# A change to a kernel

A Trainium2 kernel in Tile. Each change is traced through the code before it is run; then its result is given, and at the end why.

## The reference

~~~python
import numpy as np
import jax
import jax.numpy as jnp
def _softmax(x, axis=-1):
    return jax.nn.softmax(x, axis=axis)
def _gelu(x):
    return jax.nn.gelu(x, approximate=True)
def _silu(x):
    return jax.nn.silu(x)
def _sigmoid(x):
    return jax.nn.sigmoid(x)
def _layernorm(x, axis=-1, eps=1e-5):
    m = jnp.mean(x, axis=axis, keepdims=True)
    v = jnp.var(x, axis=axis, keepdims=True)
    return (x - m) / jnp.sqrt(v + eps)
def _scatter_add(tgt, idx, src, axis=0):
    return tgt.at[idx].add(src)
def _segment_sum(src, seg, n):
    return jax.ops.segment_sum(src, seg, n)
kernel_name = 'mk_conv_preact_d2_conv_nchw256_d268d0'
def setup_inputs(seed: int = 0):
    np.random.seed(seed)
    _w = jnp.asarray
    def _rec_inputs():
        import jax
        import jax.numpy as jnp
        _gk = jax.random.key(seed)
        x = 7.22e-05 + 1 * jax.random.normal(jax.random.fold_in(_gk, 1), (32, 256, 32, 32), jnp.float32)
        return x
    x = _rec_inputs()
    def _L0_conv_setup():
        import jax, jax.numpy as jnp
        import numpy as np
        EXP_BITS = 5
        MAN_BITS = 10
        STRIDE = 1
        PAD = 1
        def float_quantize(x, exp_bits=EXP_BITS, man=MAN_BITS):
            emax = 2 ** (exp_bits - 1) - 1
            emin = 1 - emax
            ax = jnp.abs(x)
            e = jnp.floor(jnp.log2(jnp.where(ax > 0, ax, 1.0)))
            e = jnp.clip(e, emin, emax)
            scale = jnp.exp2(e - man)
            q = jnp.round(x / scale) * scale
            maxval = (2.0 - 2.0 ** (-man)) * 2.0 ** emax
            q = jnp.clip(q, -maxval, maxval)
            return jnp.where(ax > 0, q, jnp.zeros_like(x))
        def quant_gemm(a, b):
            return float_quantize(float_quantize(a) @ float_quantize(b))
        def _unfold(x, kh, kw):
            p = jax.lax.conv_general_dilated_patches(x, (kh, kw), (STRIDE, STRIDE), [(PAD, PAD), (PAD, PAD)])
            B, CK, Ho, Wo = p.shape
            a = p.reshape(B, CK, Ho * Wo).transpose(0, 2, 1)
            return (a, Ho, Wo)
        key = jax.random.key(seed)
        k1, k2, k3 = jax.random.split(key, 3)
        B, C, H, W = (32, 256, 32, 32)
        O, K = (256, 3)
        fan_in = C * K * K
        bound = 1.0 / np.sqrt(fan_in)
        x = jax.random.normal(k1, (B, C, H, W), dtype=jnp.float32)
        weight = jax.random.uniform(k2, (O, C, K, K), dtype=jnp.float32, minval=-bound, maxval=bound)
        bias = jax.random.uniform(k3, (O,), dtype=jnp.float32, minval=-bound, maxval=bound)
        return {'x': x, 'weight': weight, 'bias': bias}
    _L0_conv_all = _L0_conv_setup()
    _L0_conv_in = {k: v for k, v in _L0_conv_all.items() if k in ('weight', 'bias', )}
    del _L0_conv_all
    def _L1_conv_setup():
        import jax, jax.numpy as jnp
        import numpy as np
        K = 7
        PAD = 3
        G = 16
        GC = 16
        BN_EPS = 1e-05
        key = jax.random.key(seed)
        ks = jax.random.split(key, 6)
        C = 256
        Cr = C // 4
        O2 = K * K * G
        x = jax.random.normal(ks[0], (4, C, 56, 56), dtype=jnp.float32)
        w1 = jax.random.normal(ks[1], (Cr, C), dtype=jnp.float32) * (1.0 / np.sqrt(C))
        bn_gamma = jnp.ones((Cr,), dtype=jnp.float32)
        bn_beta = jnp.zeros((Cr,), dtype=jnp.float32)
        bn_mean = jax.random.normal(ks[2], (Cr,), dtype=jnp.float32) * 0.1
        bn_var = jax.random.uniform(ks[3], (Cr,), dtype=jnp.float32, minval=0.5, maxval=1.5)
        w2 = jax.random.normal(ks[4], (O2, Cr), dtype=jnp.float32) * (1.0 / np.sqrt(Cr))
        b2 = jnp.zeros((O2,), dtype=jnp.float32)
        return {'x': x, 'w1': w1, 'bn_gamma': bn_gamma, 'bn_beta': bn_beta, 'bn_mean': bn_mean, 'bn_var': bn_var, 'w2': w2, 'b2': b2}
    _L1_conv_all = _L1_conv_setup()
    _L1_conv_in = {k: v for k, v in _L1_conv_all.items() if k in ('w1', 'bn_gamma', 'bn_beta', 'bn_mean', 'bn_var', 'w2', 'b2', )}
    del _L1_conv_all
    return {
        "x": x,
        "L0_conv_weight": _L0_conv_in["weight"],
        "L0_conv_bias": _L0_conv_in["bias"],
        "L1_conv_w1": _L1_conv_in["w1"],
        "L1_conv_bn_gamma": _L1_conv_in["bn_gamma"],
        "L1_conv_bn_beta": _L1_conv_in["bn_beta"],
        "L1_conv_bn_mean": _L1_conv_in["bn_mean"],
        "L1_conv_bn_var": _L1_conv_in["bn_var"],
        "L1_conv_w2": _L1_conv_in["w2"],
        "L1_conv_b2": _L1_conv_in["b2"],
    }
def reference(x, L0_conv_weight, L0_conv_bias, L1_conv_w1, L1_conv_bn_gamma, L1_conv_bn_beta, L1_conv_bn_mean, L1_conv_bn_var, L1_conv_w2, L1_conv_b2):
    import jax
    import jax.numpy as jnp
    def _L0_conv_ref(x, weight, bias):
        import jax, jax.numpy as jnp
        import numpy as np
        EXP_BITS = 5
        MAN_BITS = 10
        STRIDE = 1
        PAD = 1
        def float_quantize(x, exp_bits=EXP_BITS, man=MAN_BITS):
            emax = 2 ** (exp_bits - 1) - 1
            emin = 1 - emax
            ax = jnp.abs(x)
            e = jnp.floor(jnp.log2(jnp.where(ax > 0, ax, 1.0)))
            e = jnp.clip(e, emin, emax)
            scale = jnp.exp2(e - man)
            q = jnp.round(x / scale) * scale
            maxval = (2.0 - 2.0 ** (-man)) * 2.0 ** emax
            q = jnp.clip(q, -maxval, maxval)
            return jnp.where(ax > 0, q, jnp.zeros_like(x))
        def quant_gemm(a, b):
            return float_quantize(float_quantize(a) @ float_quantize(b))
        def _unfold(x, kh, kw):
            p = jax.lax.conv_general_dilated_patches(x, (kh, kw), (STRIDE, STRIDE), [(PAD, PAD), (PAD, PAD)])
            B, CK, Ho, Wo = p.shape
            a = p.reshape(B, CK, Ho * Wo).transpose(0, 2, 1)
            return (a, Ho, Wo)
        B = x.shape[0]
        O, C, kh, kw = weight.shape
        a, Ho, Wo = _unfold(x, kh, kw)
        a2 = a.reshape(B * Ho * Wo, C * kh * kw)
        w2 = weight.reshape(O, -1)
        out = quant_gemm(a2, w2.T) + bias[None, :]
        out = out.reshape(B, Ho * Wo, O).transpose(0, 2, 1)
        return out.reshape(B, O, Ho, Wo)
    def _L1_conv_ref(x, w1, bn_gamma, bn_beta, bn_mean, bn_var, w2, b2):
        import jax, jax.numpy as jnp
        import numpy as np
        K = 7
        PAD = 3
        G = 16
        GC = 16
        BN_EPS = 1e-05
        b, C, H, W = x.shape
        y = jnp.einsum('oc,bchw->bohw', w1, x)
        scale = bn_gamma * jax.lax.rsqrt(bn_var + BN_EPS)
        y = jax.nn.relu(y * scale[None, :, None, None] + (bn_beta - bn_mean * scale)[None, :, None, None])
        w = jnp.einsum('oc,bchw->bohw', w2, y) + b2[None, :, None, None]
        w = w.reshape(b, G, K * K, H, W)
        xp = jnp.pad(x, ((0, 0), (0, 0), (PAD, PAD), (PAD, PAD)))
        patches = jnp.stack([xp[:, :, i:i + H, j:j + W] for i in range(K) for j in range(K)], axis=2)
        patches = patches.reshape(b, G, GC, K * K, H, W)
        out = jnp.einsum('bgkhw,bgckhw->bgchw', w, patches)
        return out.reshape(b, C, H, W)
    def _gn(v, G=32, eps=1e-5):
        B_, C_, H_, W_ = v.shape
        g = v.reshape(B_, G, C_ // G, H_, W_)
        m = jnp.mean(g, axis=(2, 3, 4), keepdims=True)
        s = jnp.var(g, axis=(2, 3, 4), keepdims=True)
        return ((g - m) / jnp.sqrt(s + eps)).reshape(v.shape)
    def _ln_c(v, eps=1e-6):
        m = jnp.mean(v, axis=1, keepdims=True)
        s = jnp.var(v, axis=1, keepdims=True)
        return (v - m) / jnp.sqrt(s + eps)
    def _ln_t(v, eps=1e-5):
        m = jnp.mean(v, axis=-1, keepdims=True)
        s = jnp.var(v, axis=-1, keepdims=True)
        return (v - m) / jnp.sqrt(s + eps)
    def _to_tokens(v):
        B_, C_, H_, W_ = v.shape
        return v.reshape(B_, C_, H_ * W_).transpose(0, 2, 1)
    def _from_tokens(t, like):
        B_, C_, H_, W_ = like.shape
        return t.transpose(0, 2, 1).reshape(B_, C_, H_, W_)
    x = x + _L0_conv_ref(_gn(x), L0_conv_weight, L0_conv_bias)
    x = x + _L1_conv_ref(_gn(x), L1_conv_w1, L1_conv_bn_gamma, L1_conv_bn_beta, L1_conv_bn_mean, L1_conv_bn_var, L1_conv_w2, L1_conv_b2)
    return x
~~~

## The kernel

This version passes the check below.

~~~python
from contextlib import ExitStack
import concourse.bass as bass
import concourse.tile as tile
from concourse import mybir
from concourse.masks import make_identity
from concourse._compat import with_exitstack
F16 = mybir.dt.float16
F32 = mybir.dt.float32
AF = mybir.ActivationFunctionType
ALU = mybir.AluOpType
P = 128
B, C, H, W = 32, 256, 32, 32
N = H * W
NT = 512
RT = NT // W
CH = C // P
K0, PAD0 = 3, 1
H0 = H + 2 * PAD0
K1, PAD1 = 7, 3
H1 = H + 2 * PAD1
TAPS = K1 * K1
CR = 64
G = 16
PE_EVERY = 4
GC = C // G
GN = 8
GN_EPS = 1e-5
BN_EPS = 1e-5
F16_MAX = 65504.0
@with_exitstack
def tile_quant_conv_then_involution(
    ctx: ExitStack,
    tc: tile.TileContext,
    x: bass.AP,
    w0: bass.AP,
    bias0: bass.AP,
    w1: bass.AP,
    bn_gamma: bass.AP,
    bn_beta: bass.AP,
    bn_mean: bass.AP,
    bn_var: bass.AP,
    w2: bass.AP,
    b2: bass.AP,
    out: bass.AP,
):
    nc = tc.nc
    PSUM = bass.MemoryType.PSUM
    const = ctx.enter_context(tc.tile_pool(name="const", bufs=1))
    xpool = ctx.enter_context(tc.tile_pool(name="xpool", bufs=3))
    x1pool = ctx.enter_context(tc.tile_pool(name="x1pool", bufs=2))
    small = ctx.enter_context(tc.tile_pool(name="small", bufs=2))
    prodp = ctx.enter_context(tc.tile_pool(name="prodp", bufs=6))
    work = ctx.enter_context(tc.tile_pool(name="work", bufs=2))
    ps_w = ctx.enter_context(tc.tile_pool(name="ps_w", bufs=2, space=PSUM))
    ps_acc = ctx.enter_context(tc.tile_pool(name="ps_acc", bufs=1, space=PSUM))
    ps_m = ctx.enter_context(tc.tile_pool(name="ps_m", bufs=2, space=PSUM))
    def load_x(b):
        xt = xpool.tile([P, CH, N], F32, tag="x", name=f"x_{b}")
        nc.sync.dma_start(xt, x[b].rearrange("(h p) n -> p h n", p=P))
        return xt
    def rsqrt(v, shape, tag):
        s = small.tile(shape, F32, tag=f"{tag}_s", name=f"{tag}_s")
        nc.scalar.activation(s, v, AF.Sqrt)
        r = small.tile(shape, F32, tag=f"{tag}_r", name=f"{tag}_r")
        nc.vector.reciprocal(r, s)
        t = small.tile(shape, F32, tag=f"{tag}_t", name=f"{tag}_t")
        nc.vector.tensor_mul(t, r, r)
        nc.vector.tensor_mul(t, t, v)
        nc.vector.tensor_scalar(t, t, -0.5, 1.5, ALU.mult, ALU.add)
        o = small.tile(shape, F32, tag=f"{tag}_o", name=f"{tag}_o")
        nc.vector.tensor_mul(o, r, t)
        return o
    x_tiles = {b: load_x(b) for b in range(2)}
    avg = const.tile([P, P], F32, name="avg")
    nc.gpsimd.memset(avg, 1.0 / GN)
    avg_g = avg.rearrange("p (g r) -> p g r", r=GN)
    for base, mult, step in ((0, 1, -GN), (GN - 1, -1, GN)):
        nc.gpsimd.affine_select(
            out=avg_g,
            in_=avg_g,
            compare_op=ALU.is_ge,
            fill=0.0,
            base=base,
            pattern=[[step, P // GN], [0, GN]],
            channel_multiplier=mult,
        )
    ident = const.tile([P, P], F32, name="ident")
    make_identity(nc, ident)
    xq_pad = [const.tile([P, CH, H0, H0], F16, name=f"xq_{i}") for i in range(2)]
    xn_pad = [const.tile([P, CH, H1, H1], F32, name=f"xn_{i}") for i in range(2)]
    for t in (*xq_pad, *xn_pad):
        nc.gpsimd.memset(t, 0.0)
    wq = const.tile([P, CH, K0 * K0, C], F16, name="wq")
    w2x = const.tile([P, TAPS, G, GC], F32, name="w2x")
    with tc.tile_pool(name="stage", bufs=2) as stage:
        for kh in range(CH):
            wf = stage.tile([P, K0 * K0, C], F32, tag="wf", name=f"wf_{kh}")
            nc.scalar.dma_start(wf, w0[kh * P : (kh + 1) * P])
            nc.vector.tensor_scalar(wq[:, kh], wf, F16_MAX, -F16_MAX, ALU.min, ALU.max)
        w2s = stage.tile([P, TAPS, G], F32, tag="w2s", name="w2s", bufs=1)
        for r in range(2):
            nc.scalar.dma_start(w2s[r * CR : (r + 1) * CR], w2)
        nc.gpsimd.tensor_copy(
            w2x.rearrange("p k g c -> p (k g) c"),
            w2s.rearrange("p k g -> p (k g)").unsqueeze(2).to_broadcast([P, TAPS * G, GC]),
        )
    bias_sb = const.tile([P, CH], F32, name="bias_sb")
    nc.sync.dma_start(bias_sb, bias0.rearrange("(h p) -> p h", p=P))
    w1_sb = const.tile([P, CH, CR], F32, name="w1_sb")
    nc.sync.dma_start(w1_sb, w1.rearrange("(h p) o -> p h o", p=P))
    b2_sb = const.tile([P, CH, TAPS], F32, name="b2_sb")
    for g in range(G):
        h, r = divmod(g * GC, P)
        nc.sync.dma_start(b2_sb[r : r + GC, h, :], b2[g].partition_broadcast(GC))
    bn = const.tile([P, 4], F32, name="bn")
    for i, v in enumerate((bn_gamma, bn_beta, bn_mean, bn_var)):
        for r in range(2):
            nc.scalar.dma_start(bn[r * CR : (r + 1) * CR, i : i + 1], v.unsqueeze(1))
    bn_ve = const.tile([P, 1], F32, name="bn_ve")
    nc.vector.tensor_scalar(bn_ve, bn[:, 3:4], BN_EPS, None, ALU.add)
    bn_r = rsqrt(bn_ve, [P, 1], "bn")
    bn_scale = const.tile([P, 1], F32, name="bn_scale")
    nc.vector.tensor_mul(bn_scale, bn[:, 0:1], bn_r)
    bn_shift = const.tile([P, 1], F32, name="bn_shift")
    nc.vector.tensor_mul(bn_shift, bn[:, 2:3], bn_scale)
    nc.vector.tensor_sub(bn_shift, bn[:, 1:2], bn_shift)
    def group_norm(src, dst, pad):
        st = small.tile([P, CH, N // NT, 6], F32, tag="st", name="st")
        mv = small.tile([P, CH, 2], F32, tag="mv", name="mv")
        for h in range(CH):
            for s in range(N // NT):
                nc.vector.bn_stats(st[:, h, s, :], src[:, h, s * NT : (s + 1) * NT])
            nc.vector.bn_aggr(mv[:, h, :], st[:, h].rearrange("p s k -> p (s k)"))
            yield
        pm = ps_m.tile([P, NT], F32, tag="m", name="pm")
        nc.tensor.matmul(pm[:, :CH], avg, mv[:, :, 0], start=True, stop=True)
        mean = small.tile([P, CH], F32, tag="mean", name="mean")
        nc.vector.tensor_copy(mean, pm[:, :CH])
        yield
        d = small.tile([P, CH], F32, tag="d", name="d")
        nc.vector.tensor_sub(d, mv[:, :, 0], mean)
        nc.vector.tensor_mul(d, d, d)
        nc.vector.tensor_add(d, d, mv[:, :, 1])
        pv = ps_m.tile([P, NT], F32, tag="m", name="pv")
        nc.tensor.matmul(pv[:, :CH], avg, d, start=True, stop=True)
        yield
        ve = small.tile([P, CH], F32, tag="ve", name="ve")
        nc.vector.tensor_scalar(ve, pv[:, :CH], GN_EPS, None, ALU.add)
        rstd = rsqrt(ve, [P, CH], "gn")
        yield
        for h in range(CH):
            nc.vector.tensor_scalar(
                dst[:, h, pad : pad + H, pad : pad + W],
                src[:, h].rearrange("p (r c) -> p r c", c=W),
                mean[:, h : h + 1],
                rstd[:, h : h + 1],
                ALU.subtract,
                ALU.mult,
            )
        yield
    def front(b, state):
        xt = x_tiles.pop(b)
        xq, xn = xq_pad[b % 2], xn_pad[b % 2]
        yield from group_norm(xt, xq, PAD0)
        x1 = x1pool.tile([P, CH, N], F32, tag="x1", name=f"x1_{b}")
        for nt in range(N // NT):
            for mh in range(CH):
                pc = ps_m.tile([P, NT], F32, tag="m", name="pc")
                n = 0
                for kh in range(CH):
                    for i in range(K0):
                        for j in range(K0):
                            nc.tensor.matmul(
                                pc,
                                wq[:, kh, i * K0 + j, mh * P : (mh + 1) * P],
                                xq[:, kh, nt * RT + i : nt * RT + i + RT, j : j + W],
                                start=n == 0,
                                stop=n == CH * K0 * K0 - 1,
                            )
                            n += 1
                        yield
                q = work.tile([P, NT], F16, tag="q", name="q")
                nc.vector.tensor_scalar(q, pc, F16_MAX, -F16_MAX, ALU.min, ALU.max)
                cols = slice(nt * NT, (nt + 1) * NT)
                nc.vector.scalar_tensor_tensor(
                    x1[:, mh, cols], q, bias_sb[:, mh : mh + 1], xt[:, mh, cols], ALU.add, ALU.add
                )
                yield
        yield from group_norm(x1, xn, PAD1)
        py = ps_m.tile([P, NT], F32, tag="m", name="py")
        for nt in range(N // NT):
            r0 = PAD1 + nt * RT
            for kh in range(CH):
                nc.tensor.matmul(
                    py[nt * CR : (nt + 1) * CR, :],
                    w1_sb[:, kh, :],
                    xn[:, kh, r0 : r0 + RT, PAD1 : PAD1 + W],
                    start=kh == 0,
                    stop=kh == CH - 1,
                )
        y = work.tile([P, NT], F32, tag="y", name=f"y_{b}")
        nc.scalar.activation(y, py, AF.Relu, bias=bn_shift, scale=bn_scale)
        state[b] = (x1, xn, y)
        yield
    def involution(b, x1, xn, y, step):
        assert (TAPS - 1) % PE_EVERY == 0 and PE_EVERY > 1
        ot = work.tile([P, CH, N], F32, tag="ot", name=f"ot_{b}")
        for h in range(CH):
            acc = ps_acc.tile([P, N], F32, tag="acc", name="acc")
            accg = work.tile([P, N], F32, tag="accg", name="accg")
            for k in range(TAPS):
                i, j = divmod(k, K1)
                pw = ps_w.tile([P, N], F32, tag="pw", name="pw")
                for nt in range(N // NT):
                    rows = slice(nt * CR, (nt + 1) * CR)
                    nc.tensor.matmul(
                        pw[:, nt * NT : (nt + 1) * NT],
                        w2x[rows, k, h * P // GC : (h + 1) * P // GC, :].rearrange("p g c -> p (g c)"),
                        y[rows, :],
                        start=True,
                        stop=True,
                    )
                prod = accg if k == 1 else prodp.tile([P, N], F32, tag="prod", name="prod")
                nc.vector.scalar_tensor_tensor(
                    prod.rearrange("p (r c) -> p r c", c=W),
                    pw.rearrange("p (r c) -> p r c", c=W),
                    b2_sb[:, h, k : k + 1],
                    xn[:, h, i : i + H, j : j + W],
                    ALU.add,
                    ALU.mult,
                )
                if k % PE_EVERY == 0:
                    for nt in range(N // NT):
                        cols = slice(nt * NT, (nt + 1) * NT)
                        nc.tensor.matmul(acc[:, cols], ident, prod[:, cols], start=k == 0, stop=k == TAPS - 1)
                elif k > 1:
                    nc.gpsimd.tensor_tensor(accg, accg, prod, ALU.add)
                step()
            nc.vector.tensor_tensor(ot[:, h], acc, accg, ALU.add)
            nc.gpsimd.tensor_tensor(ot[:, h], ot[:, h], x1[:, h], ALU.add)
        nc.scalar.dma_start(out[b].rearrange("(h p) n -> p h n", p=P), ot)
    state = {}
    for _ in front(0, state):
        pass
    for b in range(B):
        if b + 2 < B:
            x_tiles[b + 2] = load_x(b + 2)
        ahead = front(b + 1, state) if b + 1 < B else iter(())
        involution(b, *state.pop(b), lambda: next(ahead, None))
        for _ in ahead:
            pass
_OUT = (B, C, H, W)
def kernel(**inputs):
    import numpy as np
    import concourse.bacc as bacc
    from concourse.bass_utils import run_bass_kernel_spmd
    v = {name: np.asarray(a) for name, a in inputs.items()}
    laid_out = {
        "x": v["x"].reshape(B, C, N),
        "w0": v["L0_conv_weight"].transpose(1, 2, 3, 0).reshape(C, K0 * K0, C),
        "bias0": v["L0_conv_bias"],
        "w1": v["L1_conv_w1"].T,
        "bn_gamma": v["L1_conv_bn_gamma"],
        "bn_beta": v["L1_conv_bn_beta"],
        "bn_mean": v["L1_conv_bn_mean"],
        "bn_var": v["L1_conv_bn_var"],
        "w2": v["L1_conv_w2"].reshape(G, TAPS, CR).transpose(2, 1, 0),
        "b2": v["L1_conv_b2"].reshape(G, TAPS),
    }
    nc = bacc.Bacc("TRN2", target_bir_lowering=False, num_devices=1)
    arrays, args = {}, []
    for name, a in laid_out.items():
        a = np.ascontiguousarray(a)
        arrays[f"in_{name}"] = a
        args.append(nc.dram_tensor(f"in_{name}", a.shape, mybir.dt.from_np(a.dtype), kind="ExternalInput").ap())
    args.append(nc.dram_tensor("out_0", (B, C, N), F32, kind="ExternalOutput").ap())
    with tile.TileContext(nc) as tc:
        tile_quant_conv_then_involution(tc, *args)
    r = run_bass_kernel_spmd(nc, [arrays], core_ids=[0])
    return r.results[0]["out_0"].reshape(_OUT)
~~~

## The check

Each version is built for the chip and then run in the instruction-level simulator with its race detector on. The run must end, and the outputs must be finite and agree with the reference within bounds. A version can fail by a data race, a semaphore race, a deadlock, NaN or inf, wrong values, a read of memory that it has not written, or a refusal by the build. The simulator fills memory that was never written with NaN and refuses most reads of bytes that still belong to an earlier tile. Tile gives a tile its slot at its first write; tiles of one tag take their slots in the order in which the code first writes them, while other ready work may be reordered; a deadlock over slots is found when the kernel is built.

## Change 1, to the kernel above

~~~diff
--- before.py
+++ after.py
@@ -17,16 +17,22 @@
 K0, PAD0 = 3, 1
 H0 = H + 2 * PAD0
 K1, PAD1 = 7, 3
-H1 = H + 2 * PAD1
 TAPS = K1 * K1
 CR = 64
 G = 16
-PE_EVERY = 4
 GC = C // G
 GN = 8
 GN_EPS = 1e-5
 BN_EPS = 1e-5
 F16_MAX = 65504.0
+Q = 4
+COLS = (tuple(range(0, 4)), tuple(range(4, 7)))
+DI = ((0, 4), (4, 7))
+BR = 8
+NB = H // BR
+T = 4
+HALF = H // 2
+XR = HALF + 2 * PAD1
 @with_exitstack
 def tile_quant_conv_then_involution(
     ctx: ExitStack,
@@ -40,19 +46,17 @@
     bn_mean: bass.AP,
     bn_var: bass.AP,
     w2: bass.AP,
-    b2: bass.AP,
     out: bass.AP,
 ):
     nc = tc.nc
     PSUM = bass.MemoryType.PSUM
     const = ctx.enter_context(tc.tile_pool(name="const", bufs=1))
     xpool = ctx.enter_context(tc.tile_pool(name="xpool", bufs=3))
-    x1pool = ctx.enter_context(tc.tile_pool(name="x1pool", bufs=2))
     small = ctx.enter_context(tc.tile_pool(name="small", bufs=2))
-    prodp = ctx.enter_context(tc.tile_pool(name="prodp", bufs=6))
     work = ctx.enter_context(tc.tile_pool(name="work", bufs=2))
+    dram = ctx.enter_context(tc.tile_pool(name="dram", bufs=2, space=bass.MemoryType.DRAM))
     ps_w = ctx.enter_context(tc.tile_pool(name="ps_w", bufs=2, space=PSUM))
-    ps_acc = ctx.enter_context(tc.tile_pool(name="ps_acc", bufs=1, space=PSUM))
+    ps_acc = ctx.enter_context(tc.tile_pool(name="ps_acc", bufs=2, space=PSUM))
     ps_m = ctx.enter_context(tc.tile_pool(name="ps_m", bufs=2, space=PSUM))
     def load_x(b):
         xt = xpool.tile([P, CH, N], F32, tag="x", name=f"x_{b}")
@@ -71,6 +75,7 @@
         nc.vector.tensor_mul(o, r, t)
         return o
     x_tiles = {b: load_x(b) for b in range(2)}
+    pixels = {}
     avg = const.tile([P, P], F32, name="avg")
     nc.gpsimd.memset(avg, 1.0 / GN)
     avg_g = avg.rearrange("p (g r) -> p g r", r=GN)
@@ -86,83 +91,96 @@
         )
     ident = const.tile([P, P], F32, name="ident")
     make_identity(nc, ident)
-    xq_pad = [const.tile([P, CH, H0, H0], F16, name=f"xq_{i}") for i in range(2)]
-    xn_pad = [const.tile([P, CH, H1, H1], F32, name=f"xn_{i}") for i in range(2)]
-    for t in (*xq_pad, *xn_pad):
-        nc.gpsimd.memset(t, 0.0)
+    shift = []
+    for v, cols in enumerate(COLS):
+        s = const.tile([P, W], F32, name=f"shift_{v}")
+        nc.gpsimd.memset(s, 0.0)
+        for q, dj in enumerate(cols):
+            rows = s[q * W : (q + 1) * W]
+            nc.gpsimd.affine_select(
+                out=rows,
+                in_=rows,
+                compare_op=ALU.not_equal,
+                fill=1.0,
+                base=PAD1 - dj,
+                pattern=[[-1, W]],
+                channel_multiplier=1,
+            )
+        shift.append(s)
+    xq = const.tile([P, CH, H0, H0], F16, name="xq")
+    nc.gpsimd.memset(xq, 0.0)
+    xpix = [const.tile([P, XR, C], F32, name=f"xpix_{i}") for i in range(2)]
+    nc.gpsimd.memset(xpix[0][:, :PAD1], 0.0)
+    nc.gpsimd.memset(xpix[1][:, XR - PAD1 :], 0.0)
+    y_pad = [const.tile([CR + 1, H, W + 2 * PAD1], F32, name=f"y_{i}") for i in range(2)]
+    for t in y_pad:
+        nc.gpsimd.memset(t[:CR], 0.0)
+        nc.gpsimd.memset(t[CR:], 1.0)
     wq = const.tile([P, CH, K0 * K0, C], F16, name="wq")
-    w2x = const.tile([P, TAPS, G, GC], F32, name="w2x")
     with tc.tile_pool(name="stage", bufs=2) as stage:
         for kh in range(CH):
             wf = stage.tile([P, K0 * K0, C], F32, tag="wf", name=f"wf_{kh}")
             nc.scalar.dma_start(wf, w0[kh * P : (kh + 1) * P])
             nc.vector.tensor_scalar(wq[:, kh], wf, F16_MAX, -F16_MAX, ALU.min, ALU.max)
-        w2s = stage.tile([P, TAPS, G], F32, tag="w2s", name="w2s", bufs=1)
-        for r in range(2):
-            nc.scalar.dma_start(w2s[r * CR : (r + 1) * CR], w2)
-        nc.gpsimd.tensor_copy(
-            w2x.rearrange("p k g c -> p (k g) c"),
-            w2s.rearrange("p k g -> p (k g)").unsqueeze(2).to_broadcast([P, TAPS * G, GC]),
-        )
+    w2_sb = const.tile([CR + 1, K1, K1 * G], F32, name="w2_sb")
+    nc.scalar.dma_start(w2_sb, w2)
     bias_sb = const.tile([P, CH], F32, name="bias_sb")
     nc.sync.dma_start(bias_sb, bias0.rearrange("(h p) -> p h", p=P))
     w1_sb = const.tile([P, CH, CR], F32, name="w1_sb")
     nc.sync.dma_start(w1_sb, w1.rearrange("(h p) o -> p h o", p=P))
-    b2_sb = const.tile([P, CH, TAPS], F32, name="b2_sb")
-    for g in range(G):
-        h, r = divmod(g * GC, P)
-        nc.sync.dma_start(b2_sb[r : r + GC, h, :], b2[g].partition_broadcast(GC))
-    bn = const.tile([P, 4], F32, name="bn")
+    bn = const.tile([CR, 4], F32, name="bn")
     for i, v in enumerate((bn_gamma, bn_beta, bn_mean, bn_var)):
-        for r in range(2):
-            nc.scalar.dma_start(bn[r * CR : (r + 1) * CR, i : i + 1], v.unsqueeze(1))
-    bn_ve = const.tile([P, 1], F32, name="bn_ve")
+        nc.scalar.dma_start(bn[:, i : i + 1], v.unsqueeze(1))
+    bn_ve = const.tile([CR, 1], F32, name="bn_ve")
     nc.vector.tensor_scalar(bn_ve, bn[:, 3:4], BN_EPS, None, ALU.add)
-    bn_r = rsqrt(bn_ve, [P, 1], "bn")
-    bn_scale = const.tile([P, 1], F32, name="bn_scale")
+    bn_r = rsqrt(bn_ve, [CR, 1], "bn")
+    bn_scale = const.tile([CR, 1], F32, name="bn_scale")
     nc.vector.tensor_mul(bn_scale, bn[:, 0:1], bn_r)
-    bn_shift = const.tile([P, 1], F32, name="bn_shift")
+    bn_shift = const.tile([CR, 1], F32, name="bn_shift")
     nc.vector.tensor_mul(bn_shift, bn[:, 2:3], bn_scale)
     nc.vector.tensor_sub(bn_shift, bn[:, 1:2], bn_shift)
-    def group_norm(src, dst, pad):
+    prodp = ctx.enter_context(tc.tile_pool(name="prodp", bufs=3))
+    def group_norm(src, dst):
         st = small.tile([P, CH, N // NT, 6], F32, tag="st", name="st")
         mv = small.tile([P, CH, 2], F32, tag="mv", name="mv")
         for h in range(CH):
             for s in range(N // NT):
                 nc.vector.bn_stats(st[:, h, s, :], src[:, h, s * NT : (s + 1) * NT])
+                yield
             nc.vector.bn_aggr(mv[:, h, :], st[:, h].rearrange("p s k -> p (s k)"))
-            yield
+        yield
         pm = ps_m.tile([P, NT], F32, tag="m", name="pm")
         nc.tensor.matmul(pm[:, :CH], avg, mv[:, :, 0], start=True, stop=True)
+        yield
         mean = small.tile([P, CH], F32, tag="mean", name="mean")
         nc.vector.tensor_copy(mean, pm[:, :CH])
-        yield
         d = small.tile([P, CH], F32, tag="d", name="d")
         nc.vector.tensor_sub(d, mv[:, :, 0], mean)
         nc.vector.tensor_mul(d, d, d)
         nc.vector.tensor_add(d, d, mv[:, :, 1])
+        yield
         pv = ps_m.tile([P, NT], F32, tag="m", name="pv")
         nc.tensor.matmul(pv[:, :CH], avg, d, start=True, stop=True)
         yield
         ve = small.tile([P, CH], F32, tag="ve", name="ve")
         nc.vector.tensor_scalar(ve, pv[:, :CH], GN_EPS, None, ALU.add)
+        yield
         rstd = rsqrt(ve, [P, CH], "gn")
+        off = small.tile([P, CH], F32, tag="off", name="off")
+        nc.vector.scalar_tensor_tensor(off, mean, -1.0, rstd, ALU.mult, ALU.mult)
         yield
         for h in range(CH):
-            nc.vector.tensor_scalar(
-                dst[:, h, pad : pad + H, pad : pad + W],
+            nc.scalar.activation(
+                dst(h),
                 src[:, h].rearrange("p (r c) -> p r c", c=W),
-                mean[:, h : h + 1],
-                rstd[:, h : h + 1],
-                ALU.subtract,
-                ALU.mult,
+                AF.Identity,
+                bias=off[:, h : h + 1],
+                scale=rstd[:, h : h + 1],
             )
         yield
-    def front(b, state):
-        xt = x_tiles.pop(b)
-        xq, xn = xq_pad[b % 2], xn_pad[b % 2]
-        yield from group_norm(xt, xq, PAD0)
-        x1 = x1pool.tile([P, CH, N], F32, tag="x1", name=f"x1_{b}")
+    def front(b):
+        xt = x_tiles[b]
+        yield from group_norm(xt, lambda h: xq[:, h, PAD0 : PAD0 + H, PAD0 : PAD0 + W])
         for nt in range(N // NT):
             for mh in range(CH):
                 pc = ps_m.tile([P, NT], F32, tag="m", name="pc")
@@ -181,73 +199,177 @@
                         yield
                 q = work.tile([P, NT], F16, tag="q", name="q")
                 nc.vector.tensor_scalar(q, pc, F16_MAX, -F16_MAX, ALU.min, ALU.max)
+                qb = work.tile([P, NT], F32, tag="qb", name="qb")
+                nc.scalar.activation(qb, q, AF.Identity, bias=bias_sb[:, mh : mh + 1])
                 cols = slice(nt * NT, (nt + 1) * NT)
-                nc.vector.scalar_tensor_tensor(
-                    x1[:, mh, cols], q, bias_sb[:, mh : mh + 1], xt[:, mh, cols], ALU.add, ALU.add
-                )
+                nc.gpsimd.tensor_tensor(xt[:, mh, cols], qb, xt[:, mh, cols], ALU.add)
                 yield
-        yield from group_norm(x1, xn, PAD1)
-        py = ps_m.tile([P, NT], F32, tag="m", name="py")
+        xn = work.tile([P, CH, N], F32, tag="xn", name=f"xn_{b}", bufs=1)
+        yield from group_norm(xt, lambda h: xn[:, h].rearrange("p (r c) -> p r c", c=W))
+        xt4 = work.tile([P, H // 4, C], F32, tag="xt4", name=f"xt4_{b}", bufs=1)
+        for r in range(0, H // 4, 2):
+            pt = ps_m.tile([P, 2, C], F32, tag="m", name="pt")
+            for s in range(2):
+                for h in range(CH):
+                    nc.tensor.transpose(
+                        pt[:, s, h * P : (h + 1) * P], xn[:, h, (r + s) * P : (r + s + 1) * P], ident
+                    )
+            nc.scalar.copy(xt4[:, r : r + 2], pt)
+            yield
+        xd = dram.tile([W, H, C], F32, tag="xd", name=f"xd_{b}")
+        for i in range(4):
+            nc.sync.dma_start(xd[:, i::4, :], xt4[i * W : (i + 1) * W])
+        pixels[b] = xd
         for nt in range(N // NT):
-            r0 = PAD1 + nt * RT
+            py = ps_m.tile([P, NT], F32, tag="m", name="py")
             for kh in range(CH):
                 nc.tensor.matmul(
-                    py[nt * CR : (nt + 1) * CR, :],
+                    py[:CR],
                     w1_sb[:, kh, :],
-                    xn[:, kh, r0 : r0 + RT, PAD1 : PAD1 + W],
+                    xn[:, kh, nt * NT : (nt + 1) * NT],
                     start=kh == 0,
                     stop=kh == CH - 1,
                 )
-        y = work.tile([P, NT], F32, tag="y", name=f"y_{b}")
-        nc.scalar.activation(y, py, AF.Relu, bias=bn_shift, scale=bn_scale)
-        state[b] = (x1, xn, y)
-        yield
-    def involution(b, x1, xn, y, step):
-        assert (TAPS - 1) % PE_EVERY == 0 and PE_EVERY > 1
-        ot = work.tile([P, CH, N], F32, tag="ot", name=f"ot_{b}")
+            nc.scalar.activation(
+                y_pad[b % 2][:CR, nt * RT : (nt + 1) * RT, PAD1 : PAD1 + W],
+                py[:CR].rearrange("p (r c) -> p r c", c=W),
+                AF.Relu,
+                bias=bn_shift,
+                scale=bn_scale,
+            )
+            yield
+    def load_pixels(b, i):
+        for q in range(Q):
+            dst = xpix[i][q * W : (q + 1) * W]
+            if i == 0:
+                nc.sync.dma_start(dst[:, PAD1:], pixels[b][:, : XR - PAD1, :])
+            else:
+                nc.sync.dma_start(dst[:, : XR - PAD1], pixels[b][:, H - (XR - PAD1) :, :])
+    def weights(b, k, v):
+        pw = ps_w.tile([P, 2, NT], F32, tag="pw", name="pw")
+        for r in range(BR):
+            for q, dj in enumerate(COLS[v]):
+                s = 2 * PAD1 - dj
+                o = (r % 4) * K1 * G
+                nc.tensor.matmul(
+                    pw[q * W : (q + 1) * W, r // 4, o : o + K1 * G],
+                    y_pad[b % 2][:, k * BR + r, s : s + W],
+                    w2_sb[:, dj, :],
+                    start=True,
+                    stop=True,
+                )
+        return pw
+    def rows_of(k, v, r0, nr, d0, d1, pw):
+        p = W * len(COLS[v])
+        half, first = divmod(k * BR, HALF)
+        src = xpix[half]
+        n = (d1 - d0) * G
+        xin = bass.AP(
+            tensor=src.tensor,
+            offset=src[:p, first + r0 + d0, 0:1].offset,
+            ap=[src[:p].ap[0], [C, nr], [GC, n], [1, GC]],
+        )
+        o = (r0 % 4) * K1 * G
+        win = (
+            pw[:p, r0 // 4, o : o + nr * K1 * G]
+            .rearrange("p (r m) -> p r m", r=nr)[:, :, d0 * G : d1 * G]
+        )
+        return p, xin, win
+    def products(b, k, v, d, pw, pool_rows):
+        d0, d1 = DI[d]
+        n = (d1 - d0) * G
+        prods = {}
+        for r0, nr, tag in ((0, 4, "pa"), (4, 2, "pb"), (6, 2, "pc")):
+            p, xin, win = rows_of(k, v, r0, nr, d0, d1, pw)
+            pt = prodp.tile([P, nr, d1 - d0, C], F32, tag=tag, name=tag, bufs=2 if nr == 4 else 3)
+            o = pt[:p].rearrange("p r d (g c) -> p r (d g) c", c=GC)
+            if r0 >= pool_rows:
+                ws = work.tile([P, nr, n], F32, tag="ws", name="ws", bufs=3)
+                nc.scalar.copy(ws[:p], win)
+                nc.gpsimd.tensor_tensor(
+                    o, ws[:p].unsqueeze(3).to_broadcast([p, nr, n, GC]), xin, ALU.mult
+                )
+            else:
+                nc.vector.tensor_tensor(o, win.unsqueeze(3).to_broadcast([p, nr, n, GC]), xin, ALU.mult)
+            for t in range(r0 // 2, (r0 + nr) // 2):
+                prods[t] = pt[:, 2 * t - r0 : 2 * t - r0 + 2]
+        return prods
+    def sums(acc, v, d, prods):
+        d0, d1 = DI[d]
+        p = W * len(COLS[v])
+        for i in range(d0, d1):
+            for t in range(T):
+                nc.tensor.matmul(
+                    acc[t * W : (t + 1) * W, :],
+                    shift[v][:p],
+                    prods[t][:p, :, i - d0, :],
+                    start=v == 0 and i == 0,
+                    stop=v == len(COLS) - 1 and i == K1 - 1,
+                )
+    def finish(b, k, acc):
+        ob = work.tile([P, 2, C], F32, tag="ob", name="ob")
+        nc.scalar.copy(ob, acc.rearrange("p (r c) -> p r c", c=C))
+        yield
+        po = ps_m.tile([P, CH, T, 2, W], F32, tag="m", name="po")
         for h in range(CH):
-            acc = ps_acc.tile([P, N], F32, tag="acc", name="acc")
-            accg = work.tile([P, N], F32, tag="accg", name="accg")
-            for k in range(TAPS):
-                i, j = divmod(k, K1)
-                pw = ps_w.tile([P, N], F32, tag="pw", name="pw")
-                for nt in range(N // NT):
-                    rows = slice(nt * CR, (nt + 1) * CR)
-                    nc.tensor.matmul(
-                        pw[:, nt * NT : (nt + 1) * NT],
-                        w2x[rows, k, h * P // GC : (h + 1) * P // GC, :].rearrange("p g c -> p (g c)"),
-                        y[rows, :],
-                        start=True,
-                        stop=True,
-                    )
-                prod = accg if k == 1 else prodp.tile([P, N], F32, tag="prod", name="prod")
-                nc.vector.scalar_tensor_tensor(
-                    prod.rearrange("p (r c) -> p r c", c=W),
-                    pw.rearrange("p (r c) -> p r c", c=W),
-                    b2_sb[:, h, k : k + 1],
-                    xn[:, h, i : i + H, j : j + W],
-                    ALU.add,
-                    ALU.mult,
-                )
-                if k % PE_EVERY == 0:
-                    for nt in range(N // NT):
-                        cols = slice(nt * NT, (nt + 1) * NT)
-                        nc.tensor.matmul(acc[:, cols], ident, prod[:, cols], start=k == 0, stop=k == TAPS - 1)
-                elif k > 1:
-                    nc.gpsimd.tensor_tensor(accg, accg, prod, ALU.add)
-                step()
-            nc.vector.tensor_tensor(ot[:, h], acc, accg, ALU.add)
-            nc.gpsimd.tensor_tensor(ot[:, h], ot[:, h], x1[:, h], ALU.add)
-        nc.scalar.dma_start(out[b].rearrange("(h p) n -> p h n", p=P), ot)
-    state = {}
-    for _ in front(0, state):
-        pass
-    for b in range(B):
-        if b + 2 < B:
-            x_tiles[b + 2] = load_x(b + 2)
-        ahead = front(b + 1, state) if b + 1 < B else iter(())
-        involution(b, *state.pop(b), lambda: next(ahead, None))
-        for _ in ahead:
+            for r in range(2):
+                nc.tensor.transpose(po[:, h, :, r, :], ob[:, r, h * P : (h + 1) * P], ident)
+        yield
+        xt = x_tiles[b]
+        cols = slice(k * BR * W, (k + 1) * BR * W)
+        nc.vector.tensor_tensor(
+            xt[:, :, cols], po.rearrange("p h t r j -> p h (t r j)"), xt[:, :, cols], ALU.add
+        )
+        if k == NB - 1:
+            nc.scalar.dma_start(out[b].rearrange("(h p) n -> p h n", p=P), xt)
+            x_tiles.pop(b)
+        yield
+    groups = [(b, k, v) for b in range(B) for k in range(NB) for v in range(len(COLS))]
+    with tc.manual_schedule():
+        for _ in front(0):
+            pass
+        load_pixels(0, 0)
+        ahead = iter(())
+        ending = iter(())
+        pw = weights(*groups[0])
+        last = None
+        acc = None
+        def sum_last():
+            nonlocal last, acc, ending
+            if last is None:
+                return
+            (b, k, v), d, prods = last
+            if (v, d) == (0, 0):
+                acc = ps_acc.tile([P, NT], F32, tag="acc", name="acc")
+            sums(acc, v, d, prods)
+            last = None
+            if (v, d) == (len(COLS) - 1, len(DI) - 1):
+                ending = finish(b, k, acc)
+        for n, (b, k, v) in enumerate(groups):
+            if (k, v) == (0, 0):
+                load_pixels(b, 1)
+                if b + 2 < B:
+                    x_tiles[b + 2] = load_x(b + 2)
+                ahead = front(b + 1) if b + 1 < B else iter(())
+            if (k, v) == (NB - 1, 0):
+                for _ in ahead:
+                    pass
+                if b + 1 < B:
+                    load_pixels(b + 1, 0)
+            now = pw
+            for d in range(len(DI)):
+                prods = products(b, k, v, d, now, 4 if (v, d) == (1, 0) else 6)
+                if d == 0 and n + 1 < len(groups):
+                    pw = weights(*groups[n + 1])
+                for _ in range(2):
+                    next(ahead, None)
+                sum_last()
+                last = (b, k, v), d, prods
+                next(ending, None)
+                for _ in range(2):
+                    next(ahead, None)
+        sum_last()
+        for _ in ending:
             pass
 _OUT = (B, C, H, W)
 def kernel(**inputs):
@@ -255,6 +377,8 @@
     import concourse.bacc as bacc
     from concourse.bass_utils import run_bass_kernel_spmd
     v = {name: np.asarray(a) for name, a in inputs.items()}
+    w2 = v["L1_conv_w2"].reshape(G, K1, K1, CR).transpose(3, 2, 1, 0).reshape(CR, K1, K1 * G)
+    b2 = v["L1_conv_b2"].reshape(G, K1, K1).transpose(2, 1, 0).reshape(1, K1, K1 * G)
     laid_out = {
         "x": v["x"].reshape(B, C, N),
         "w0": v["L0_conv_weight"].transpose(1, 2, 3, 0).reshape(C, K0 * K0, C),
@@ -264,8 +388,7 @@
         "bn_beta": v["L1_conv_bn_beta"],
         "bn_mean": v["L1_conv_bn_mean"],
         "bn_var": v["L1_conv_bn_var"],
-        "w2": v["L1_conv_w2"].reshape(G, TAPS, CR).transpose(2, 1, 0),
-        "b2": v["L1_conv_b2"].reshape(G, TAPS),
+        "w2": np.concatenate([w2, b2]),
     }
     nc = bacc.Bacc("TRN2", target_bir_lowering=False, num_devices=1)
     arrays, args = {}, []
~~~

### Trace

1. Hunks, in order.
- Constants: `H1` and `PE_EVERY` go; `COLS`, `DI`, `BR=8`, `NB=4`, `T=4`, `HALF=16`, `XR=22` arrive.
- Pools: `x1pool` goes, a DRAM pool (2) arrives, `ps_acc` goes to 2, and `prodp` opens after `stage`.
- Constants in SBUF: `shift`, a single `xq`, `xpix[2]`, `y_pad[2]`, `w2_sb`; `bn` shrinks to 64 partitions.
- `group_norm`: normalisation moves to ScalarE with `off`, and yields move.
- `front`: adds into `xt` in place, transposes into `xt4`, writes DRAM `xd`, fills `y_pad`.
- Involution becomes `load_pixels`, `weights`, `products`, `sums`, `finish`, pipelined under `tc.manual_schedule()`.
- Host: `w2` becomes [65,7,112] with the bias as its last row.

2. Does PSUM fit? `pw` is [P,2,512] fp32, 2 banks × 2; `acc` 1 × 2; tag `m` 1 × 2. That makes 8 banks, exactly all. `pt`, `po` and `py` are each 2048 bytes.

3. Does SBUF fit?
- `x`: 3 × 8192 = 24576.
- `work`: q 2048, qb 4096, xn 8192, xt4 8192, ws 3 × 512 = 1536, ob 4096, giving 28160.
- Large constants: avg and ident 1024, shift 256, xq 4624, xpix 45056, y 9728, wq 9216, w2 3136, w1 512, giving 73552.
- `prodp`: pa 2 × 16384, pb 3 × 8192, pc 3 × 8192, giving 81920.
- Sum 208208. Small tiles, each padded to 32 bytes, add about 1200, so about 209400 against about 212,800. The old kernel with `stage` open held about 211500 before small tiles, so this fits. `stage` (18432) is closed before `prodp` opens.

4. Is the shifted weight right? Partition p of group q is input column p, whose output column is j = p+3-dj. `y_pad` column `s + p` = 6-dj+p = j+3, as padded. For j outside the image the ones row still yields b2. Does that leak? `shift` is 1 only where p+3-dj-j = 0 for j in 0..31, so such a p has no column and is dropped. Rows 96..127 of `shift[1]` are unused because `p` = 96.

5. Host layout: reshape(G,7,7,CR).transpose(3,2,1,0) gives [CR, dj, di·16+g]; `weights` selects `w2_sb[:, dj, :]`, and `win` slices `d0 * G : d1 * G` as (di,g). The bias row is arranged alike, and K=65 matches on both operands.

6. Image rows. Half 0: xpix rows 3..21 hold image rows 0..18, rows 0..2 are zero. Half 1: rows 0..18 hold image rows 13..31, rows 19..21 are zero. Trip k=0, r=0, di=0 reads row 0, zero. Trip k=1, r=7, di=6 reads 8+7+6=21, image row 18. Trip k=3, r=7, di=6 reads row 21, zero padding. The hand-built `xin` has steps 256, 16, 1 and stays inside row-major `xpix`; its partitions come from dim 0 only.

7. `xd`: block r of `xt4` holds pixels 128r..128r+127, so partition 32i+col is image row 4r+i; `xd[:, i::4, :]` matches. The writes precede `load_pixels` through a DRAM tile, which carries the dependency.

8. PSUM flags. In `weights`, four single matmuls with start share one bank and quadrant. Does a later start erase earlier results? The Trainium skill's PSUM page says first_mm clears bits, never data, and none of these accumulates. In `sums`, four accumulation groups are open in one bank, but t occupies quadrant t; the same page makes groups in different quadrants independent. Start falls once per t (v=0, i=0), stop at v=1, i=6.

9. Is an output starting at partition 96 legal? `pw[q * W ...]` and `acc[t * W ...]` reach it with 32 columns. The TensorE page lists 0/32/64/96 as tile starts. K is 65, 96 or 128 from partition 0.

10. Engines. GpSimd touches only SBUF: `ws` is copied out by ScalarE first. ScalarE and VectorE may both read bank 1 of `pw` (rows 6-7 and 4-5); it is one tile, and Tile serialises same-bank pairs. The tensor_tensor patterns have three free dims. Only [:p] of `pt` is written, and only [:p] is read.

11. `finish`: `ob` is [(t,j), r, c]; the transpose goes into `po[:, h, :, r, :]`, an fp32 stepped output, so the half-word hazard does not arise. Pixel order (t,r,j) is row 2t+r. Whether the transpose builder accepts a 3-D output is not printed; element counts agree at 128.

12. Slots. `pa` (2): step s+1 needs the slot of s-1, whose `sums` were issued in step s. `pw` n+1 reuses n-1, fully read. `acc` n+2 follows n's `ob` copy. Tag `m`: `po` is written, then up to four front advances follow before the add that reads it. Four `pt` tiles could be written in that time. Does that lock? Each `pt` is copied out in the same advance, so the other slot frees each time, and slots come from a free pool. This closes.

13. Tag `x`, three slots. At b=1, `load_x(3)` is written while x_0, x_1, x_2 are live: x_0's last reader, `out[0]`, sits in `finish(0,3)`, started only in the first step of b=1 and reaching its DMA in that image's third step. So the first write of x_3 precedes x_0's release in code order. Is there a cycle? The load sits on the sync queue after `load_pixels(1, 1)`. Everything before `out[0]` runs on TensorE, ScalarE, VectorE and GpSimd: the last `sums`, the `ob` copy, `po`, the add. They use xpix[0] for k<2 and x_2, loaded earlier. The next sync instruction, an `xd_2` write, comes later still. So there is no cycle if only the queue waits. If `manual_schedule` allotted slots strictly in global code order it would lock; its semantics are not shown.

14. Reuse across images. `y_pad[b%2]` is rewritten by front(b+2) during b+1, after all `weights` of b. `xpix[0]` reloads at k=3 after k=0,1; `xpix[1]` reloads at the next k=0. `xq`, `xn` and `xt4` are single, and their readers precede the next front's writes.

15. Numerics. `off` = -mean·rstd; Identity gives x·rstd+off, the same to rounding. `q` is fp16, `qb` adds bias, GpSimd adds x. `xt` is then x1, normalised into `xn`, and later receives the involution sum.

16. Weighing. No wrong index or unwritten read was found. The riskiest new access is `x_tiles[b + 2] = load_x(b + 2)` ahead of the previous image's output DMA. It is closed by the releasing work needing nothing that the sync queue issues after `nc.sync.dma_start(xt, ...)`. The unseen builder rules (`manual_schedule`, the transpose output shape) are the residual risk. A pass is forecast, with a slot deadlock as the likeliest alternative.

Verdict before the run: it passes the check (chance of passing: 60 in 100).

### Result

The version passed the check. It also gave the right result on a Trainium2 chip.

## Why change 1 passed

A near version gave wrong values:

~~~text
output 0 (32, 256, 32, 32): relative error 4.243e-01 (under 2e-2 is asked for); farthest at (7, 142, 28, 4): 17.710786819458008 for -14.618734359741211
~~~

From that version to this one:

~~~diff
--- before.py
+++ after.py
@@ -76,4 +76,5 @@
         return o
     x_tiles = {b: load_x(b) for b in range(2)}
+    pixels = {}
     avg = const.tile([P, P], F32, name="avg")
     nc.gpsimd.memset(avg, 1.0 / GN)
@@ -219,11 +220,5 @@
         for i in range(4):
             nc.sync.dma_start(xd[:, i::4, :], xt4[i * W : (i + 1) * W])
-        for i in range(2):
-            for q in range(Q):
-                dst = xpix[i][q * W : (q + 1) * W]
-                if i == 0:
-                    nc.sync.dma_start(dst[:, PAD1:], xd[:, : XR - PAD1, :])
-                else:
-                    nc.sync.dma_start(dst[:, : XR - PAD1], xd[:, H - (XR - PAD1) :, :])
+        pixels[b] = xd
         for nt in range(N // NT):
             py = ps_m.tile([P, NT], F32, tag="m", name="py")
@@ -244,4 +239,11 @@
             )
             yield
+    def load_pixels(b, i):
+        for q in range(Q):
+            dst = xpix[i][q * W : (q + 1) * W]
+            if i == 0:
+                nc.sync.dma_start(dst[:, PAD1:], pixels[b][:, : XR - PAD1, :])
+            else:
+                nc.sync.dma_start(dst[:, : XR - PAD1], pixels[b][:, H - (XR - PAD1) :, :])
     def weights(b, k, v):
         pw = ps_w.tile([P, 2, NT], F32, tag="pw", name="pw")
@@ -327,4 +329,5 @@
         for _ in front(0):
             pass
+        load_pixels(0, 0)
         ahead = iter(())
         ending = iter(())
@@ -345,12 +348,13 @@
         for n, (b, k, v) in enumerate(groups):
             if (k, v) == (0, 0):
-                for _ in ahead:
-                    pass
+                load_pixels(b, 1)
                 if b + 2 < B:
                     x_tiles[b + 2] = load_x(b + 2)
                 ahead = front(b + 1) if b + 1 < B else iter(())
-            if (k, v) == (NB - 1, len(COLS) - 1):
+            if (k, v) == (NB - 1, 0):
                 for _ in ahead:
                     pass
+                if b + 1 < B:
+                    load_pixels(b + 1, 0)
             now = pw
             for d in range(len(DI)):
~~~

The easiest place to break is `xpix`: one pair of buffers serves every image while `front(b + 1)` runs inside image b. The halves have different last readers. `xpix[0]` is read for k = 0, 1 and `xpix[1]` for k = 2, 3.

The code reloads each half only after its last read has been written out. `load_pixels(b + 1, 0)` stands at `(k, v) == (NB - 1, 0)`, after the drain that sets `pixels[b + 1]`. `load_pixels(b, 1)` stands at `(0, 0)`, after image b-1's last `products`.

The near version reloaded both halves inside `front`. Up to that point `front` yields 11 + 28 + 11 + 4 = 54 times, so the loads come with advance 55. At eight advances a group, that is the end of group (3, 0), after its last `products`. Both steps of group (b, 3, 1) then multiplied image b's weights for dj = 4..6 with image b+1's pixels, in output rows 24..31, for every image that has a successor.

The message fits: values are finite but wrong, and the farthest point `(7, 142, 28, 4)` has row 28 and image 7. Tile's dependencies follow the order in which the code writes accesses, so they kept this wrong order faithfully and no race appeared. That rule comes from Tile and the code; the message names only the point.

The trace in hindsight. Step 14 decided it: "`xpix[0]` reloads at k=3 after k=0,1; `xpix[1]` reloads at the next k=0" is the true order. It stated this without running the advances, and step 16 ranked the `x` slot as the riskiest access instead.

One sentence is false, without harm to the verdict: step 12's "Four `pt` tiles could be written in that time". The `pt` tiles belong to advances 51 to 54 of `front`, and only 48 advances run before the drain at `(NB - 1, 0)`, where no `po` is waiting for its add.

Steps 11 and 13 left builder behaviour open, and step 12 leaned on slots coming from a free pool. The result settles that the 3-D transpose output and `manual_schedule` build, that the slots of `m` and `x` do not lock, and that the space in step 3 suffices.

To carry over. When work for the next item is interleaved with the current one, find for each shared buffer the last read of the old item in code order. Check that the refill is written after it, because Tile preserves a wrong order as faithfully as a right one.
